# Grouped attention: the value projection computed transposed and turned on TensorE, with the two side PSUM banks renumbered for fifteen uses a trip

A Trainium2 kernel in raw Bass, reviewed for correctness before it was run.

## The reference

~~~python
import numpy as np
import jax
import jax.numpy as jnp
def _softmax(x, axis=-1):
    return jax.nn.softmax(x, axis=axis)
def _gelu(x):
    return jax.nn.gelu(x, approximate=True)
def _silu(x):
    return jax.nn.silu(x)
def _sigmoid(x):
    return jax.nn.sigmoid(x)
def _layernorm(x, axis=-1, eps=1e-05):
    m = jnp.mean(x, axis=axis, keepdims=True)
    v = jnp.var(x, axis=axis, keepdims=True)
    return (x - m) / jnp.sqrt(v + eps)
def _scatter_add(tgt, idx, src, axis=0):
    return tgt.at[idx].add(src)
def _segment_sum(src, seg, n):
    return jax.ops.segment_sum(src, seg, n)
kernel_name = 'mk_sandwich_d2_jaxref_r4_b7c72c'
def setup_inputs(seed: int=0):
    np.random.seed(seed)
    _w = jnp.asarray
    def _L0_attn_setup():
        import jax, jax.numpy as jnp
        import numpy as np
        key = jax.random.key(seed)
        B, C, N = (8, 64, 512)
        x = jax.random.normal(key, (B, C, N), dtype=jnp.float32)
        return {'x': x}
    _L0_attn_in = _L0_attn_setup()
    def _L0_ffn_setup():
        import math
        import jax, jax.numpy as jnp
        import numpy as np
        DIM = 512
        RANK = 8
        B, T = (4, 1024)
        def _orthogonal(key, n):
            a = jax.random.normal(key, (n, n), dtype=jnp.float32)
            q, r = jnp.linalg.qr(a)
            q = q * jnp.sign(jnp.diagonal(r))[None, :]
            return q
        key = jax.random.key(seed)
        kx, kf = jax.random.split(key)
        x = jax.random.normal(kx, (B, T, DIM), dtype=jnp.float32)
        fkeys = jax.random.split(kf, RANK)
        factors = jnp.stack([_orthogonal(fkeys[r], DIM) * (r + 1) ** (-0.5) for r in range(RANK)])
        bias = jnp.zeros((DIM,), dtype=jnp.float32)
        return {'x': x, 'factors': factors, 'bias': bias}
    _L0_ffn_in = _L0_ffn_setup()
    def _L1_attn_setup():
        import jax, jax.numpy as jnp
        import numpy as np
        DIMS = 512
        HEAD_DIM = 64
        NUM_HEADS = DIMS // HEAD_DIM
        GQA_HEADS = 2
        EPS = 1e-08
        key = jax.random.key(seed)
        ks = jax.random.split(key, 6)
        b, s = (2, 512)
        kv_dims = HEAD_DIM * GQA_HEADS
        x = jax.random.normal(ks[0], (b, s, DIMS), dtype=jnp.float32)
        Wq = jax.random.normal(ks[1], (DIMS, DIMS), dtype=jnp.float32) * 0.02
        Wk = jax.random.normal(ks[2], (kv_dims, DIMS), dtype=jnp.float32) * 0.02
        Wv = jax.random.normal(ks[3], (kv_dims, DIMS), dtype=jnp.float32) * 0.02
        Wo = jax.random.normal(ks[4], (DIMS, DIMS), dtype=jnp.float32) * 0.02
        norm_scale = jnp.ones((DIMS,), dtype=jnp.float32)
        split_scale = jnp.full((DIMS,), 0.1, dtype=jnp.float32)
        return {'x': x, 'norm_scale': norm_scale, 'split_scale': split_scale, 'Wq': Wq, 'Wk': Wk, 'Wv': Wv, 'Wo': Wo}
    _L1_attn_in = _L1_attn_setup()
    def _L1_ffn_setup():
        import jax, jax.numpy as jnp
        import numpy as np
        HIDDEN = 512
        INTER = 1408
        B, S = (2, 512)
        def _ternary(key, shape):
            return jax.random.randint(key, shape, -1, 2).astype(jnp.float32)
        key = jax.random.key(seed)
        ks = jax.random.split(key, 7)
        x = jax.random.normal(ks[0], (B, S, HIDDEN), dtype=jnp.float32)
        gate_w = _ternary(ks[1], (INTER, HIDDEN))
        up_w = _ternary(ks[2], (INTER, HIDDEN))
        down_w = _ternary(ks[3], (HIDDEN, INTER))
        gate_s = jax.random.uniform(ks[4], (INTER,), minval=0.01, maxval=0.1, dtype=jnp.float32)
        up_s = jax.random.uniform(ks[5], (INTER,), minval=0.01, maxval=0.1, dtype=jnp.float32)
        down_s = jax.random.uniform(ks[6], (HIDDEN,), minval=0.01, maxval=0.1, dtype=jnp.float32)
        return {'x': x, 'gate_w': gate_w, 'up_w': up_w, 'down_w': down_w, 'gate_s': gate_s, 'up_s': up_s, 'down_s': down_s}
    _L1_ffn_in = _L1_ffn_setup()
    _d = {'L0_attn_x': _L0_attn_in['x'], 'L0_ffn_factors': _L0_ffn_in['factors'], 'L0_ffn_bias': _L0_ffn_in['bias'], 'L1_attn_norm_scale': _L1_attn_in['norm_scale'], 'L1_attn_split_scale': _L1_attn_in['split_scale'], 'L1_attn_Wq': _L1_attn_in['Wq'], 'L1_attn_Wk': _L1_attn_in['Wk'], 'L1_attn_Wv': _L1_attn_in['Wv'], 'L1_attn_Wo': _L1_attn_in['Wo'], 'L1_ffn_gate_w': _L1_ffn_in['gate_w'], 'L1_ffn_up_w': _L1_ffn_in['up_w'], 'L1_ffn_down_w': _L1_ffn_in['down_w'], 'L1_ffn_gate_s': _L1_ffn_in['gate_s'], 'L1_ffn_up_s': _L1_ffn_in['up_s'], 'L1_ffn_down_s': _L1_ffn_in['down_s']}
    _x0 = _d['L0_attn_x']
    _d['L0_attn_x'] = jax.random.normal(jax.random.fold_in(jax.random.key(seed), 1), (8, 512, 512), dtype=_x0.dtype)
    del _x0
    return _d
def reference(L0_attn_x, L0_ffn_factors, L0_ffn_bias, L1_attn_norm_scale, L1_attn_split_scale, L1_attn_Wq, L1_attn_Wk, L1_attn_Wv, L1_attn_Wo, L1_ffn_gate_w, L1_ffn_up_w, L1_ffn_down_w, L1_ffn_gate_s, L1_ffn_up_s, L1_ffn_down_s):
    def _L0_attn_ref(x):
        import jax, jax.numpy as jnp
        import numpy as np
        scores = jnp.einsum('bci,bcj->bij', x, x)
        weights = jax.nn.softmax(scores, axis=-1)
        context = jnp.einsum('bij,bcj->bci', weights, x)
        return context
    def _L0_ffn_ref(x, factors, bias):
        import math
        import jax, jax.numpy as jnp
        import numpy as np
        DIM = 512
        RANK = 8
        B, T = (4, 1024)
        def _orthogonal(key, n):
            a = jax.random.normal(key, (n, n), dtype=jnp.float32)
            q, r = jnp.linalg.qr(a)
            q = q * jnp.sign(jnp.diagonal(r))[None, :]
            return q
        rank = factors.shape[0]
        mixed = jnp.einsum('btd,rde->bte', x, factors)
        mixed = mixed / math.sqrt(rank) + bias
        return mixed
    def _L1_attn_ref(x, norm_scale, split_scale, Wq, Wk, Wv, Wo):
        import jax, jax.numpy as jnp
        import numpy as np
        DIMS = 512
        HEAD_DIM = 64
        NUM_HEADS = DIMS // HEAD_DIM
        GQA_HEADS = 2
        EPS = 1e-08
        b, s, d = x.shape
        H, G, dh = (NUM_HEADS, GQA_HEADS, HEAD_DIM)
        hpg = H // G
        nrm = jnp.linalg.norm(x, axis=-1, keepdims=True) * d ** (-0.5)
        h = norm_scale * x / (nrm + EPS) * split_scale
        q = (h @ Wq.T).reshape(b, s, H, dh)
        k = (h @ Wk.T).reshape(b, s, G, dh)
        v = (h @ Wv.T).reshape(b, s, G, dh)
        q = q.transpose(0, 2, 1, 3).reshape(b, G, hpg, s, dh)
        k = k.transpose(0, 2, 1, 3)
        v = v.transpose(0, 2, 1, 3)
        scores = jnp.einsum('bghsd,bgtd->bghst', q, k) / np.float32(np.sqrt(dh))
        attn = jax.nn.softmax(scores, axis=-1)
        out = jnp.einsum('bghst,bgtd->bghsd', attn, v)
        out = out.reshape(b, H, s, dh).transpose(0, 2, 1, 3).reshape(b, s, H * dh)
        return x + out @ Wo.T
    def _L1_ffn_ref(x, gate_w, up_w, down_w, gate_s, up_s, down_s):
        import jax, jax.numpy as jnp
        import numpy as np
        HIDDEN = 512
        INTER = 1408
        B, S = (2, 512)
        def _ternary(key, shape):
            return jax.random.randint(key, shape, -1, 2).astype(jnp.float32)
        b, s, h = x.shape
        xf = x.reshape(b * s, h)
        g = jnp.einsum('th,ih->ti', xf, gate_w) * gate_s
        u = jnp.einsum('th,ih->ti', xf, up_w) * up_s
        hdn = jax.nn.silu(g) * u
        out = jnp.einsum('ti,hi->th', hdn, down_w) * down_s
        return out.reshape(b, s, -1)
    x = L0_attn_x
    x = x + _layernorm(_L0_attn_ref(_layernorm(x, axis=-1)), axis=-1)
    x = x + _layernorm(_L0_ffn_ref(_layernorm(x, axis=-1), L0_ffn_factors, L0_ffn_bias), axis=-1)
    x = x + _layernorm(_L1_attn_ref(_layernorm(x, axis=-1), L1_attn_norm_scale, L1_attn_split_scale, L1_attn_Wq, L1_attn_Wk, L1_attn_Wv, L1_attn_Wo), axis=-1)
    x = x + _layernorm(_L1_ffn_ref(_layernorm(x, axis=-1), L1_ffn_gate_w, L1_ffn_up_w, L1_ffn_down_w, L1_ffn_gate_s, L1_ffn_up_s, L1_ffn_down_s), axis=-1)
    return x
_drawn_inputs = setup_inputs
def setup_inputs(seed=0):
    import zlib
    import numpy as np
    out = dict(_drawn_inputs(seed))
    spreads = {'L0_ffn_bias': (0.0, 0.1),
     'L1_attn_norm_scale': (1.0, 0.6),
     'L1_attn_split_scale': (0.10000000149011612, 0.6)}
    factors = {'L1_attn_Wq': 8.0, 'L1_attn_Wk': 8.0, 'L1_attn_Wv': 8.0, 'L1_attn_Wo': 8.0}
    for name, (base, spread) in spreads.items():
        noise = np.random.default_rng([zlib.crc32(name.encode()), seed]).standard_normal(out[name].shape)
        drawn = base * np.exp(spread * noise) if base else spread * noise
        out[name] = jnp.asarray(drawn.astype(out[name].dtype))
    for name, factor in factors.items():
        out[name] = (out[name] * factor).astype(out[name].dtype)
    return out
~~~

## The kernel before

This version passed the check below.

Parts that the change does not touch are left out, as marked.

~~~python
from contextlib import ExitStack
import concourse.bass as bass
from concourse import mybir
P = 128
B = 8
N = 512
T = N // P
HEADS = 8
GROUPS = 2
DH = 64
HPG = HEADS // GROUPS
INTER = 1408
IT = INTER // P
RANK = 8
EPS = 1e-5
EPS_RMS = 1e-8
F32 = mybir.dt.float32
F32R = mybir.dt.float32r
I32 = mybir.dt.int32
ALU = mybir.AluOpType
ACT = mybir.ActivationFunctionType
AX = mybir.AxisListType.X
# ... lines 23 to 30 left out
def blocks_of(row):
    return row.rearrange("p (t c) -> p t c", t=T)
def products(nc, out, pairs):
    for n, (lhsT, rhs) in enumerate(pairs):
        last = nc.tensor.matmul(out, lhsT, rhs, start=(n == 0), stop=(n == len(pairs) - 1))
    return last
def wait_alone(eng, s, sem, value):
    eng.wait_ge(sem, value)
    if not isinstance(value, int):
        eng.sem_inc(s.waits_passed, 1)
def over_batches(eng, body):
    body(0, 0, True, False)
# ... lines 43 to 66 left out
class FirstNorm:
    def __init__(self, nc, s, stack, name):
        def sb(what, shape):
            return stack.enter_context(nc.sbuf_tensor(f"{name}_{what}", shape, F32, side="right"))
        def sem(what):
            return s.stack.enter_context(nc.semaphore(f"{name}_{what}"))
# ... lines 73 to 88 left out
def attention_and_map(nc, s, resident, x_in, xt_in, factors, bias, x_out, attention_buffers, following):
    if True:
        def sb(name, shape, dt=F32):
            return resident.enter_context(nc.sbuf_tensor(name, shape, dt))
        def sem(name):
            return s.stack.enter_context(nc.semaphore("a0_" + name))
# ... lines 95 to 134 left out
        score = [s.banks.enter_context(nc.psum_tensor(f"score{i}", [P, N], F32)) for i in range(2)]
        turned = [s.banks.enter_context(nc.psum_tensor(f"turned{i}", [P, N], F32)) for i in range(2)]
        context = [s.banks.enter_context(nc.psum_tensor(f"context{i}", [P, N], F32)) for i in range(T)]
# ... lines 138 to 155 left out
        def map_sem(name):
            return s.stack.enter_context(nc.semaphore("f0_" + name))
# ... lines 158 to 319 left out
        def _(act):
# ... lines 321 to 327 left out
            def copy_upper(b, t):
                act.wait_ge(scored, b * T + t + 1)
                nc.scalar.copy(upper[t][:, :], score[t % 2][:, (t + 1) * P:]).then_inc(copied, 1)
            def exp(b, p, t):
                act.wait_ge(max_ready, b * T + t + 1)
# ... lines 333 to 337 left out
            def hi_of_xt(b, p, t):
                if t % 2 == 0:
                    act.wait_ge(xt_loaded[t // 2], b * 16 + 16)
                if t == 0 and b >= 2:
                    act.wait_ge(ctx_ready, (b - 1) * T)
                nc.scalar.copy(xth[p][:, t, :], xt[:, t, :]).then_inc(xth_ready, 1)
            def hi_of_prob(b, p, g):
                act.wait_ge(turn_ready, b * T + g + 1)
                nc.scalar.copy(pth[p][:, :, block_at(g)], blocks_of(turned[g % 2][:, :])).then_inc(hi_ready, 1)
            def norm(b, t):
                act.wait_ge(oscales, b * 2 + t // 2 + 1)
# ... lines 349 to 364 left out
            def map_hi(b, p, t):
# ... lines 366 to 368 left out
                if t == 0 and b >= 2:
                    act.wait_ge(mix_ready, (b - 1) * T)
                nc.scalar.copy(m_xth[p][:, :, block_at(t)], blocks_of(m_turned[t % 2][:, :])).then_inc(m_hi_ready, 1)
            def map_norm(b, t):
                if t == 0:
# ... lines 374 to 382 left out
            def body(b, p, first, last):
                if last:
                    act.wait_ge(factor_summed, (B - 1) * 16)
                    nc.scalar.copy(mh[:, :, :], s.factor_sum[:, :, :]).then_inc(weights, 1)
                hi_of_xt(b, p, 0)
                hi_of_xt(b, p, 1)
# ... lines 389 to 467 left out
        def _(dve):
# ... lines 469 to 494 left out
            def maximum(b, p, t):
# ... lines 496 to 498 left out
                nc.vector.reduce_max(neg_max[:, p * T + t:p * T + t + 1], score[t % 2][:, :], AX,
                                     negate=True).then_inc(max_ready, 1)
            def inverse(b, p, t):
                dve.wait_ge(exp_ready, b * T + t + 1)
# ... lines 503 to 707 left out
        def _(pe):
            def scores(b, p, t, first):
# ... lines 710 to 719 left out
                for k in range(T):
                    if first and t == 0:
                        pe.wait_ge(xl_ready, k + 1)
                    for l, r in ((xh, xh), (xl, xh), (xh, xl)):
                        own = nc.tensor.matmul(score[t % 2][:, t * P:], l[p][:, k, block_at(t)], r[p][:, k, t * P:],
                                               start=(k == 0 and l is xh and r is xh),
                                               stop=(k == T - 1 and r is xl))
                own.then_inc(scored, 1)
            def turn(b, p, g, first):
                pe.wait_ge(prob_ready, b * T + g + 1)
# ... lines 730 to 800 left out
def prepare(nc, s):
    s.identity = s.stack.enter_context(nc.sbuf_tensor("identity", [P, P], F32))
    s.minus_half = s.stack.enter_context(nc.sbuf_tensor("minus_half", [P, T], F32))
    s.minus_one = s.stack.enter_context(nc.sbuf_tensor("minus_one", [P, T], F32))
    s.eps_rms = s.stack.enter_context(nc.sbuf_tensor("eps_rms", [P, T], F32))
    s.waits_passed = s.stack.enter_context(nc.semaphore("waits_passed"))
    zeroed = s.stack.enter_context(nc.semaphore("identity_zeroed"))
    with nc.Block() as block:
        @block.gpsimd
        def _(pool):
            nc.gpsimd.memset(s.minus_half[:, :], -0.5)
            nc.gpsimd.memset(s.minus_one[:, :], -1.0)
            nc.gpsimd.memset(s.eps_rms[:, :], EPS_RMS)
            nc.gpsimd.memset(s.identity[:, :], 0.0).then_inc(zeroed, 1)
            pool.wait_ge(zeroed, 1)
            nc.gpsimd.affine_select(out=s.identity[:, :], in_=s.identity[:, :], compare_op=ALU.not_equal,
                                    fill=1.0, base=0, pattern=[[-1, P]], channel_multiplier=1)
HALF = (slice(0, DH), slice(DH, P))
UNITS = HEADS * T
TURN_LAG = 4
OUT_LAG = 9
SUM_LAG = OUT_LAG + 2
NAMES = ["q1", "q2", "q3", "h0", "h1", "wo0", "wo1", "h2", "h3", "wo2", "wo3", "k", "v", "q0"]
SPLIT = [name for name in NAMES if name[0] != "w"]
STATS = (0, 1, 2, 2)
SCALES = (3, 4)
H = (5, 6, 10, 11)
CONVERT = (20, 24, 32, 39)
SHARE, SHARE_BESIDE_OUT = 8, 4
def side_schedule():
    shares, end = [], {}
    waiting = [(name, {"h": 1, "v": 3 * T * T}.get(name[0], 3 * T)) for name in NAMES]
    at = 0
    for u in range(UNITS):
        shares.append([])
        room = SHARE_BESIDE_OUT if (u - OUT_LAG) % T < 2 else SHARE
        while waiting and room > 0:
            name, count = waiting[0]
            cost = {"h": 2, "v": 0.5}.get(name[0], 1)
            i = NAMES.index(name)
            earliest = [end[n] + (2 if n[0] == "w" else 3) for n in NAMES[i - 2:i - 1] if n in end]
            earliest += {"wo0": [CONVERT[-1] - UNITS + 2], "k": [end.get("h3", 0) + 3],
                         "h0": [H[0] + 2], "h1": [H[1] + 2]}.get(name, [])
            if at == 0 and earliest and max(earliest) > u:
                break
            step = min(count - at, max(1, int(room / cost)))
            shares[u].append((name, at, at + step, at + step == count))
            room -= step * cost
            at += step
            if at == count:
                end[name] = u
                waiting.pop(0)
                at = 0
    assert not waiting
    return shares, end
SHARES, END = side_schedule()
AHEAD = sum(name[0] in "hkv" or name == "q0" for name in NAMES)
WO = [END[f"wo{t}"] for t in range(T)]
RESIDUAL = [at - 1 for at in WO]
NORM = [WO[-1] + 4 + t for t in range(T)]
ADD = [at + 1 for at in NORM]
def side_at(name):
    return (AHEAD + SPLIT.index(name)) % 2 if name in SPLIT else (AHEAD + NAMES.index(name) + T) % 2
def side_use(b, name):
    if isinstance(b, int) and b <= 0:
        return AHEAD + b * len(SPLIT) + SPLIT.index(name)
    j = NAMES.index(name)
    if isinstance(b, int) and b >= B - 1 and name[0] == "w":
        missing = [n for n in NAMES[:j] if n[0] != "w" and (b == B or n[0] != "q")]
        j -= len(missing) + (AHEAD if b == B else 0)
    return b * len(NAMES) + (AHEAD - T + j)
def side_split(b, name):
    return b * len(SPLIT) + (AHEAD + SPLIT.index(name) + 1)
def side_works(u, first, last, drain):
    return [w for w in SHARES[u] if side_runs(w[0], first, last, drain)]
def side_done(u, first, last, drain, lag):
    return [name for name in NAMES if END[name] + lag == u and side_runs(name, first, last, drain)]
def side_runs(name, first, last, drain):
    if name[0] == "w":
        return not first
    return not drain and (not last or name in ("q1", "q2", "q3"))
def attention_fetch(nc, s, stack, norm_scale, split_scale, wq_t, wk_t, wv_t, wo_t, x_in):
    def sb(name, shape):
        return stack.enter_context(nc.sbuf_tensor("g_" + name, shape, F32, side="right"))
# ... lines 885 to 889 left out
    s.w_loaded = s.stack.enter_context(nc.semaphore("a1_w_loaded"))
    s.x_first_loaded = s.stack.enter_context(nc.semaphore("a1_x_first_loaded"))
    def fetch(sp, when):
        if when == "start":
            for dst, src in ((s.prob[:, :, :], wq_t), (s.total[:, :, :], wo_t),
                             (blocks_of(s.out_sum[:, 0, :]), wk_t), (blocks_of(s.out_sum[:, 1, :]), wv_t)):
                sp.dma_start(dst, src.rearrange("(k p) n -> p k n", p=P)).then_inc(s.w_loaded, 16)
            for dst, src in ((s.feature[:, 0, :], norm_scale), (s.feature[:, 1, :], split_scale)):
                sp.dma_start(dst, src).then_inc(s.w_loaded, 16)
        else:
            sp.dma_start(s.x_pair[:, 0, :, :], rows_of(x_in, 0)).then_inc(s.x_first_loaded, 16)
    return fetch
def attention_tensors(nc, s, stack):
    def sb(name, shape, dt=F32):
        return stack.enter_context(nc.sbuf_tensor("g_" + name, shape, dt))
    g = Shared()
    KV = GROUPS * DH
    g.wqh, g.wql = sb("wqh", [P, T, N], F32R), sb("wql", [P, T, N], F32R)
    g.wkh, g.wkl = sb("wkh", [P, T, KV], F32R), sb("wkl", [P, T, KV], F32R)
    g.wvh, g.wvl = sb("wvh", [P, T, KV], F32R), sb("wvl", [P, T, KV], F32R)
    g.hth, g.htl = sb("hth", [P, T, N], F32R), sb("htl", [P, T, N], F32R)
    g.res = sb("res", [P, T, N])
    g.oh, g.ol = sb("oh", [P, T, N], F32R), sb("ol", [P, T, N], F32R)
    g.h, g.xn = sb("h", [P, 2, N]), sb("xn", [P, 2, N])
    g.kh, g.kl = sb("kh", [P, 2, GROUPS, N], F32R), sb("kl", [P, 2, GROUPS, N], F32R)
    g.v = sb("v", [P, 2, T, GROUPS, 2 * DH], F32R)
    g.q = sb("q", [P, HEADS, N], F32R)
    g.woh, g.wol = sb("woh", [P, T, N], F32R), sb("wol", [P, T, N], F32R)
    g.pth, g.ptl = sb("pth", [P, 2, T, N], F32R), sb("ptl", [P, 2, T, N], F32R)
    g.v_lo_part = sb("v_lo_part", [DH, 2, N])
    g.var, g.power, g.exponents = sb("var", [P, 2, T]), sb("power", [P, 2, T]), sb("exponents", [P, 2, T])
    g.shift = sb("shift", [P, T])
    g.kept = sb("kept", [P, 2, 2, T])
    g.rms, g.inv_rms = sb("rms", [P, T]), sb("inv_rms", [P, T])
    g.hs, g.hshift = sb("hs", [P, T]), sb("hshift", [P, T])
    g.obn, g.omv = sb("obn", [P, T, 6]), sb("omv", [P, T, 2])
    g.ove, g.ors, g.oshift = sb("ove", [P, T]), sb("ors", [P, T]), sb("oshift", [P, T])
    g.neg_max, g.row_sum, g.inv_sum = sb("neg_max", [P, 4]), sb("row_sum", [P, 4]), sb("inv_sum", [P, 4])
    def sem(name):
        return s.stack.enter_context(nc.semaphore("a1_" + name))
    g.features_ready, g.wq_hi, g.wq_lo = sem("features_ready"), sem("wq_hi"), sem("wq_lo")
    g.wkv_hi, g.wkv_lo, g.wo_hi = sem("wkv_hi"), sem("wkv_lo"), sem("wo_hi")
    return g
def grouped_attention(nc, s, x_in, x_out, fetch, norm_in, following):
    if True:
        def sem(name):
            return s.stack.enter_context(nc.semaphore("a1_" + name))
        own, rest = s.g, s.first_map
        wqh, wql, wkh, wkl, wvh, wvl = own.wqh, own.wql, own.wkh, own.wkl, own.wvh, own.wvl
        woh, wol, hth, htl, res, h, q = own.woh, own.wol, own.hth, own.htl, own.res, own.h, own.q
        kh, kl, v, pth, ptl, oh, ol = own.kh, own.kl, own.v, own.pth, own.ptl, own.oh, own.ol
        v_lo_part, xn = own.v_lo_part, own.xn
        x, prob, total, out_sum, feature = s.x_pair, s.prob, s.total, s.out_sum, s.feature
        bn, mv = norm_in.bn, norm_in.mv
        var, power, exponents = own.var, own.power, own.exponents
        shift, kept, rms, inv_rms, hs, hshift = own.shift, own.kept, own.rms, own.inv_rms, own.hs, own.hshift
        obn, omv, ove, ors, oshift = own.obn, own.omv, own.ove, own.ors, own.oshift
        neg_max, row_sum, inv_sum = own.neg_max, own.row_sum, own.inv_sum
        score, turned, output, side = s.score, s.turned, s.output, s.side
        x_loaded = [s.x_first_loaded, sem("x_loaded1")]
        res_loaded, stored = sem("res_loaded"), sem("stored")
        s.attended_stored = stored
        own_bn, stats, pool_step, scales = norm_in.own_bn, norm_in.stats, sem("pool_step"), sem("scales")
        h_ready, kept_ready, exponents_set = sem("h_ready"), sem("kept_ready"), sem("exponents_set")
        side_ready, side_hi, side_free = sem("side_ready"), sem("side_hi"), sem("side_free")
        scored, max_ready, exp_ready = sem("scored"), sem("max_ready"), sem("exp_ready")
        inv_ready, prob_ready = sem("inv_ready"), sem("prob_ready")
# ... lines 957 to 998 left out
        def _(pool):
            pool.sem_inc(added, T)
            pool.sem_inc(ol_ready, T)
            def scales_of(b, p, part):
                at = b * 6
                if part == 0:
                    if not is_first(b):
                        pool.wait_ge(h_ready, b * T)
                        pool.wait_ge(kept_ready, b)
                        if not isinstance(b, int):
                            pool.sem_inc(s.waits_passed, 1)
                    wait_alone(pool, s, stats, b + 1)
                    nc.gpsimd.tensor_scalar(var[:, 0, :], mv[:, :, 1], EPS, None, ALU.add)
# ... lines 1012 to 1069 left out
            rest.pool_end()
            pool.wait_ge(own.wo_hi, 1)
            nc.gpsimd.tensor_tensor(wol[:, :, :], total[:, :, :], woh[:, :, :].bitcast(F32), ALU.subtract)
            def step(b, p, u, first, last, drain):
# ... lines 1074 to 1092 left out
            def body(b, p, first, last):
                for u in range(UNITS):
                    step(b, p, u, first, last, False)
            written_out(body)
            for u in range(WO[-1] + 3):
                if u == WO[1]:
                    following.row_scales(nc, s, pool)
                step(B, 0, u, False, True, True)
        @block.scalar
        def _(act):
            def h_of(b, p, t):
                if t == 0:
                    act.wait_ge(scales, b + 1)
                nc.scalar.activation(h[:, t % 2, :], x[:, p, t, :], ACT.Identity, bias=hshift[:, t:t + 1],
                                     scale=hs[:, t:t + 1]).then_inc(h_ready, 1)
            def hi_of(b, p, name):
                act.wait_ge(side_ready, side_use(b, name) + 1)
                src = side[side_at(name)]
                if name[0] == "h":
                    t = int(name[1])
                    last = nc.scalar.copy(hth[:, :, t * P:(t + 1) * P], blocks_of(src[:, :]))
                elif name[0] == "q":
                    m = int(name[1])
                    for e, half in enumerate(HALF):
                        last = nc.scalar.copy(q[half, 2 * m + e, :], src[half, :])
                elif name == "k":
                    for g in range(GROUPS):
                        for half in HALF:
                            last = nc.scalar.copy(kh[half, 1 - p, g, :], src[HALF[g], :])
                else:
                    last = nc.scalar.copy(v[:, 1 - p, :, :, 0:DH],
                                          src[:, :].rearrange("p (t g d) -> p t g d", t=T, g=GROUPS))
                last.then_inc(side_hi, 1)
            def repeat_k_lo(b, p):
                act.wait_ge(side_free, side_use(b, "k") + 1)
                for g in range(GROUPS):
                    last = nc.scalar.copy(kl[HALF[1 - g], 1 - p, g, :], kl[HALF[g], 1 - p, g, :].bitcast(F32))
                last.then_inc(k_repeated, 1)
            def exp(g, u, first):
# ... lines 1132 to 1137 left out
            def v_lo_of(head, hd):
                act.wait_ge(out_ready, head + 1)
                nc.scalar.copy(v_lo_part[:, hd % 2, :], output[hd % 2][HALF[1], :]).then_inc(part_ready, 1)
            def norm(b, t):
                if t == 0:
# ... lines 1143 to 1150 left out
            for t in range(2):
                hi_of(-1, 1, f"h{t}")
                h_of(0, 0, t + 2)
            rest.norm(B - 2, 0)
            hi_of(-1, 1, "h2")
            rest.norm(B - 2, 1)
            hi_of(-1, 1, "h3")
            rest.norm(B - 2, 2)
            rest.norm(B - 2, 3)
            act.wait_ge(rest.turn_ready, B * T)
            hi_of(-1, 1, "k")
            act.wait_ge(rest.mix_ready, (B - 1) * T)
            hi_of(-1, 1, "v")
            hi_of(-1, 1, "q0")
            repeat_k_lo(-1, 1)
            act.wait_ge(rest.mix_ready, B * T)
            nc.scalar.copy(woh[:, :, :], total[:, :, :]).then_inc(own.wo_hi, 1)
            for t in range(T):
                rest.norm(B - 1, t)
            def step(b, p, u, first, last, drain):
                g = b * UNITS + u
                turn_u = u - TURN_LAG
                if not (first and turn_u < 0) and not (drain and turn_u >= 0):
                    if turn_u % T == 0 and not (first and turn_u < 2 * T):
                        act.wait_ge(out_ready, b * HEADS + turn_u // T - 1)
                    act.wait_ge(turn_ready, g - TURN_LAG + 1)
                    at = turn_u % T
                    nc.scalar.copy(pth[:, (turn_u // T) % 2, :, at * P:(at + 1) * P],
                                   blocks_of(turned[turn_u % 2][:, :])).then_inc(hi_ready, 1)
                for name in side_done(u, first, last, drain, 1):
                    if name in SPLIT:
                        hi_of(b, p, name)
                if not drain:
                    exp(g, u, first)
# ... lines 1185 to 1200 left out
        def _(dve):
# ... lines 1202 to 1208 left out
                    last.then_inc(own_bn, 1)
                    if not is_first(b):
                        dve.wait_ge(scales, b)
                    wait_alone(dve, s, own_bn, b + 1)
                    for t in range(T):
                        last = nc.vector.bn_aggr(mv[:, t, :], bn[:, t, :])
                    last.then_inc(stats, 1)
            def lo_of(b, p, name):
                dve.wait_ge(side_hi, side_split(b, name))
                src = side[side_at(name)]
                if name[0] == "h":
                    cols = slice(int(name[1]) * P, (int(name[1]) + 1) * P)
                    last = nc.vector.tensor_tensor(htl[:, :, cols], blocks_of(src[:, :]),
                                                   hth[:, :, cols].bitcast(F32), ALU.subtract)
                elif name[0] == "q":
                    m = int(name[1])
                    for e, half in enumerate(HALF):
                        last = nc.vector.tensor_tensor(q[HALF[1 - e], 2 * m + e, :], src[half, :],
                                                       q[half, 2 * m + e, :].bitcast(F32), ALU.subtract)
                elif name == "k":
                    for g in range(GROUPS):
                        last = nc.vector.tensor_tensor(kl[HALF[g], 1 - p, g, :], src[HALF[g], :],
                                                       kh[HALF[g], 1 - p, g, :].bitcast(F32), ALU.subtract)
                else:
                    last = nc.vector.tensor_tensor(v[:, 1 - p, :, :, DH:],
                                                   src[:, :].rearrange("p (t g d) -> p t g d", t=T, g=GROUPS),
                                                   v[:, 1 - p, :, :, 0:DH].bitcast(F32), ALU.subtract)
                last.then_inc(side_free, 1)
            def total_of(b, use, t):
                dve.wait_ge(side_ready, use + 1)
                dve.wait_ge(xn_ready, b * T + t + 1)
                dve.wait_ge(added, b * T + t + 1)
                nc.vector.tensor_tensor(total[:, t, :], side[side_at(f"wo{t}")][:, :], xn[:, t % 2, :],
                                        ALU.add).then_inc(total_ready, 1)
                dve.wait_ge(total_ready, b * T + t + 1 + 2)
                nc.vector.bn_stats(obn[:, t, :], total[:, t, :]).then_inc(side_free, 1)
                if t == T - 1:
                    wait_alone(dve, s, side_free, use + 1)
                    for t in range(T):
                        last = nc.vector.bn_aggr(omv[:, t, :], obn[:, t, :])
                    last.then_inc(ostats, 1)
            def sum_of(b, hd):
# ... lines 1251 to 1254 left out
                nc.vector.tensor_tensor(out_sum[HALF[hd % 2], m % T, :], output[hd % 2][HALF[0], :],
                                        v_lo_part[:, hd % 2, :], ALU.add).then_inc(sum_ready, 1)
            def hi_of_output(b, m):
                dve.wait_ge(sum_ready, b * HEADS + 2 * m + 2)
# ... lines 1259 to 1261 left out
            def mixed_of(t):
                rest.mixed_of(B - 1, t)
                rest.tile_output_stats(B - 1, t)
            dve.sem_inc(total_ready, 2)
            dve.wait_ge(s.mixed_stored[4], 16)
            lo_of(-1, 1, "h0")
            lo_of(-1, 1, "h1")
            mixed_of(0)
            lo_of(-1, 1, "h2")
            lo_of(-1, 1, "h3")
            mixed_of(1)
            mixed_of(2)
            lo_of(-1, 1, "k")
            lo_of(-1, 1, "v")
            lo_of(-1, 1, "q0")
            mixed_of(3)
            rest.output_stats(B - 1)
            for t in range(T):
                rest.last_add(t)
            def step(b, p, u, first, last, drain):
                g = b * UNITS + u
                if not drain:
                    dve.wait_ge(scored, g + 1)
                    at = u % 4
                    nc.vector.reduce_max(neg_max[:, at:at + 1], score[u % 2][:, :], AX,
                                         negate=True).then_inc(max_ready, 1)
                if (u > 0 or not first) and (not drain or u == 0):
                    at = (u - 1) % 4
                    dve.wait_ge(exp_ready, g)
                    nc.vector.reciprocal(inv_sum[:, at:at + 1], row_sum[:, at:at + 1]).then_inc(inv_ready, 1)
                for name in side_done(u, first, last, drain, 2):
                    if name in SPLIT:
                        lo_of(b, p, name)
                turn_u = u - TURN_LAG
                if not (first and turn_u < 0) and not (drain and turn_u >= 0):
# ... lines 1297 to 1299 left out
                    nc.vector.tensor_tensor(ptl[:, at, :, cols], blocks_of(turned[turn_u % 2][:, :]),
                                            pth[:, at, :, cols].bitcast(F32), ALU.subtract).then_inc(lo_ready, 1)
                for name in side_done(u, first, last, drain, 1):
                    if name not in SPLIT:
# ... lines 1304 to 1320 left out
            for u in range(WO[-1] + 2):
                if u == WO[0]:
                    dve.wait_ge(s.ffn_x_loaded, 16)
                    following.statistics(nc, dve, [x[:, 0, t, :] for t in range(T)])
                step(B, 0, u, False, True, True)
            for t in range(T):
                dve.wait_ge(normed_ready, (B - 1) * T + t + 1)
                nc.vector.tensor_tensor(res[:, t, :], res[:, t, :], total[:, t, :], ALU.add).then_inc(last_added, 1)
        @block.tensor
        def _(pe):
            def side_bank(use):
                if not (isinstance(use, int) and use < 2):
                    pe.wait_ge(side_free, use - 1)
            def turn_h(b, use, t):
                side_bank(use)
                pe.wait_ge(h_ready, b * T + t + 1)
                for k in range(T):
                    cols = slice(k * P, (k + 1) * P)
                    last = nc.tensor.transpose(side[side_at(f"h{t}")][:, cols], h[:, t % 2, cols], s.identity[:, :])
                last.then_inc(side_ready, 1)
            def split(lh, ll, rh, rl):
                return ((lh, rh), (ll, rh), (lh, rl))
            def side_share(b, name, start, end, done):
                use, out = side_use(b, name), side[side_at(name)]
                if name[0] == "h":
                    return turn_h(b + 1, use, int(name[1]))
                if start == 0:
                    side_bank(use)
                if name == "k" and start == 0:
                    pe.wait_ge(side_free, side_use(b, "h3") + 1)
                if name == "wo0" and start == 0:
                    pe.wait_ge(ol_ready, (b + 1) * T)
                for m in range(start, end):
                    k, n, bank_cols = m // 3 % T, m % 3, slice(0, N)
                    if name == "v":
                        cols = bank_cols = slice(m // (3 * T) * P, (m // (3 * T) + 1) * P)
                        pairs = split(hth[:, k, cols], htl[:, k, cols], wvh[:, k, :], wvl[:, k, :])
                    elif name == "k":
                        pairs = split(wkh[:, k, :], wkl[:, k, :], hth[:, k, :], htl[:, k, :])
                    else:
                        cols = slice(int(name[-1]) * P, (int(name[-1]) + 1) * P)
                        pairs = (split(wqh[:, k, cols], wql[:, k, cols], hth[:, k, :], htl[:, k, :])
                                 if name[0] == "q" else
                                 split(oh[:, k, cols], ol[:, k, cols], woh[:, k, :], wol[:, k, :]))
                    last = nc.tensor.matmul(out[:, bank_cols], *pairs[n], start=(k == 0 and n == 0),
                                            stop=(k == T - 1 and n == 2))
                if done:
                    last.then_inc(side_ready, 1)
            def last_mix(t):
                rest.mixes(B - 1, (B - 1) % 2, t)
            pe.wait_ge(rest.ctx_normed, B * T)
            turn_h(0, 0, 0)
            turn_h(0, 1, 1)
            last_mix(0)
            turn_h(0, 2, 2)
            turn_h(0, 3, 3)
            last_mix(1)
            last_mix(2)
            pe.wait_ge(own.wkv_lo, T)
            side_share(-1, "k", 0, 3 * T, True)
            side_share(-1, "v", 0, 3 * T * T, True)
            pe.wait_ge(own.wq_lo, T)
            side_share(-1, "q0", 0, 3 * T, True)
            last_mix(3)
            pe.wait_ge(rest.lo_ready, B * T)
            def step(b, p, u, first, last, drain):
                g = b * UNITS + u
                turn_u = u - TURN_LAG
                if not (first and turn_u < 0) and not (drain and turn_u >= 0):
                    pe.wait_ge(prob_ready, g - TURN_LAG + 1)
                    if first and turn_u < 2:
                        pe.wait_ge(rest.mixed_ready, (B - 1) * T + turn_u + 1)
                    if not (first and turn_u < 2):
                        pe.wait_ge(lo_ready, g - TURN_LAG - 1)
                    for k in range(T):
                        cols = slice(k * P, (k + 1) * P)
                        mm = nc.tensor.transpose(turned[turn_u % 2][:, cols], prob[:, turn_u % 4, cols],
                                                 s.identity[:, :])
                    mm.then_inc(turn_ready, 1)
                if not drain:
                    hd, row = u // T, u % T
                    if u == 0:
                        pe.wait_ge(side_free, side_use(b, "q1"))
                        pe.wait_ge(k_repeated, b + 1)
                    elif u % (2 * T) == 0:
                        pe.wait_ge(side_free, side_use(b, f"q{u // (2 * T)}") + 1)
                    if not (first and u < 2):
                        pe.wait_ge(exp_ready, g - 1)
                    lhsT = q[:, hd, row * P:(row + 1) * P]
                    products(nc, score[u % 2][:, :], [(lhsT, kh[:, p, hd // HPG, :]), (lhsT, kl[:, p, hd // HPG, :])]
                             ).then_inc(scored, 1)
                out_u = u - OUT_LAG
                if out_u % T < 2 and not (first and out_u < 0) and not (drain and out_u >= 0):
# ... lines 1414 to 1418 left out
                    for t in (out_u % T * 2, out_u % T * 2 + 1):
                        lhsT = v[:, p if out_u >= 0 else 1 - p, t, hd % HEADS // HPG, :]
                        nc.tensor.matmul(output[hd % 2][:, :], lhsT, pth[:, hd % 2, t, :],
                                         start=(t == 0), stop=False)
# ... lines 1423 to 1434 left out
INNER_PAIRS = IT + T // 2
# ... lines 1436 to 1439 left out
def ffn_fetch(nc, s, gate_t, up_t, down_t, x_in):
    s.ffn_x_loaded = s.stack.enter_context(nc.semaphore("f1_x_first_loaded"))
    s.ffn_raw_loaded = s.stack.enter_context(nc.semaphore("f1_raw_first_loaded"))
    def fetch(sp):
        sp.dma_start(s.x_pair[:, 0, :, :], rows_of(x_in, 0)).then_inc(s.ffn_x_loaded, 16)
        for j, src in enumerate((gate_t, up_t, down_t)):
            sp.dma_start(s.x_pair[:, 1, j, :], src[0, :, :]).then_inc(s.ffn_raw_loaded, 16)
    return fetch
def gated_ffn(nc, s, gate_t, up_t, down_t, gate_s, up_s, down_s, x_in, out, norm_in):
    with ExitStack() as ctx:
        def sb(name, shape, dt=F32):
            return ctx.enter_context(nc.sbuf_tensor("f_" + name, shape, dt))
        def sem(name):
            return s.stack.enter_context(nc.semaphore("f1_" + name))
        def bank(name):
            return ctx.enter_context(nc.psum_tensor("f_" + name, [P, N], F32))
# ... lines 1456 to 1490 left out
        def _(sp):
            sp.wait_ge(s.attended_stored, (B + 1) * 16)
            for dst, src in ((inner_scale[:, 0, :], gate_s), (inner_scale[:, 1, :], up_s),
                             (down_scale[:, :], down_s.partition_broadcast(P))):
                sp.dma_start(dst, src).then_inc(scale_loaded, 16)
            for i in range(1, IT):
                if i >= 2:
                    sp.wait_ge(wl_ready, i - 1)
                for j, src in enumerate((gate_t, up_t, down_t)):
                    sp.dma_start(raw[i % 2][:, j, :], src[i, :, :]).then_inc(raw_loaded[i % 2], 16)
            sp.wait_ge(wl_ready, IT)
            sp.dma_start(x[:, 1, :, :], rows_of(x_in, 1)).then_inc(x_loaded[1], 16)
# ... lines 1503 to 1553 left out
        def _(act):
# ... lines 1555 to 1583 left out
            def body(b, p, first, last):
                for i in range(IT):
                    if first:
                        act.wait_ge(raw_loaded[i % 2], (i // 2 + 1) * 48)
                        nc.scalar.copy(wh[:, i, :, :], raw[i % 2]).then_inc(wh_ready, 1)
                    silu_of(b, p, i, first)
                    if 2 <= i < 2 + T and not first:
# ... lines 1591 to 1599 left out
        def _(dve):
# ... lines 1601 to 1613 left out
            def lo_of_xt(b, t, at):
                dve.wait_ge(th_ready, b * T + t + 1)
                cols = slice(t * P, (t + 1) * P)
                nc.vector.tensor_tensor(xtl[:, :, cols], blocks_of(inner[at][:, :]),
                                        xth[:, :, cols].bitcast(F32), ALU.subtract).then_inc(tl_ready, 1)
            def hidden_of(b, p, i, first):
                dve.wait_ge(up_ready, b * IT + i + 1)
# ... lines 1621 to 1687 left out
        def _(pe):
# ... lines 1689 to 1696 left out
            def inner_of(b, p, i, first, with_lo):
# ... lines 1698 to 1703 left out
                for j, done in ((0, gate_ready), (1, up_ready)):
                    pairs = []
                    for k in range(T):
                        cols = slice(k * P, (k + 1) * P)
                        pairs += [(wh[:, i, j, cols], xth[:, k, :]), (wh[:, i, j, cols], xtl[:, k, :])]
                        if with_lo:
                            pairs.append((wl[:, i, j, cols], xth[:, k, :]))
                    products(nc, inner[pair_at(p, i) + j][:, :], pairs).then_inc(done, 1)
            def down_of(b, p, i, first, with_lo):
                pe.wait_ge(hl_ready, b * IT + i + 1)
# ... lines 1714 to 1747 left out
def four_blocks(nc, x_in, xt_in, factors, bias, norm_scale, split_scale, wq_t, wk_t, wv_t, wo_t,
                gate_t, up_t, down_t, gate_s, up_s, down_s, out):
    x_mixed = nc.dram_tensor("x_mixed", [B, N, N], F32).ap()
    x_attended = nc.dram_tensor("x_attended", [B, N, N], F32).ap()
    with ExitStack() as stack:
# ... lines 1753 to 1757 left out
        with ExitStack() as tensors, ExitStack() as started, ExitStack() as banks, nc.Block() as s.block:
            s.banks = banks
            def attention_buffers():
                s.x_pair = stack.enter_context(nc.sbuf_tensor("x_pair", [P, 2, T, N], F32, side="right"))
# ... lines 1762 to 1769 left out
def kernel(L0_attn_x, L0_ffn_factors, L0_ffn_bias, L1_attn_norm_scale, L1_attn_split_scale,
# ... lines 1771 to 1789 left out
    args = [nc.dram_tensor(name, a.shape, F32, kind="ExternalInput").ap() for name, a in arrays.items()]
    out = nc.dram_tensor("out", (B, N, N), F32, kind="ExternalOutput")
# ... lines 1792 to 1795 left out
~~~

## The change

The value projection used 48 narrow matmuls with 128 output columns. It is now computed like K, as 12 matmuls of 512 columns giving V transposed ("vt"). ScalarE copies that result to `v_turned`, and four TensorE transposes in a new side use ("v") restore the token-major layout. A trip now has fifteen side uses, an odd number, so the bank follows from the use number. The prologue, the schedule and the wait before the first scores are adapted to the new order.

~~~diff
--- before.py
+++ after.py
@@ -819,28 +819,28 @@
 UNITS = HEADS * T
 TURN_LAG = 4
 OUT_LAG = 9
 SUM_LAG = OUT_LAG + 2
-NAMES = ["q1", "q2", "q3", "h0", "h1", "wo0", "wo1", "h2", "h3", "wo2", "wo3", "k", "v", "q0"]
+NAMES = ["q1", "q2", "q3", "h0", "h1", "wo0", "wo1", "h2", "h3", "wo2", "wo3", "k", "vt", "q0", "v"]
 SPLIT = [name for name in NAMES if name[0] != "w"]
 STATS = (0, 1, 2, 2)
 SCALES = (3, 4)
 H = (5, 6, 10, 11)
 CONVERT = (20, 24, 32, 39)
 SHARE, SHARE_BESIDE_OUT = 8, 4
 def side_schedule():
     shares, end = [], {}
-    waiting = [(name, {"h": 1, "v": 3 * T * T}.get(name[0], 3 * T)) for name in NAMES]
+    waiting = [(name, 1 if name[0] == "h" or name == "v" else 3 * T) for name in NAMES]
     at = 0
     for u in range(UNITS):
         shares.append([])
         room = SHARE_BESIDE_OUT if (u - OUT_LAG) % T < 2 else SHARE
         while waiting and room > 0:
             name, count = waiting[0]
-            cost = {"h": 2, "v": 0.5}.get(name[0], 1)
+            cost = 2 if name[0] == "h" or name == "v" else 1
             i = NAMES.index(name)
             earliest = [end[n] + (2 if n[0] == "w" else 3) for n in NAMES[i - 2:i - 1] if n in end]
-            earliest += {"wo0": [CONVERT[-1] - UNITS + 2], "k": [end.get("h3", 0) + 3],
+            earliest += {"wo0": [CONVERT[-1] - UNITS + 2], "k": [end.get("h3", 0) + 3], "v": [end.get("vt", 0) + 3],
                          "h0": [H[0] + 2], "h1": [H[1] + 2]}.get(name, [])
             if at == 0 and earliest and max(earliest) > u:
                 break
             step = min(count - at, max(1, int(room / cost)))
@@ -858,10 +858,10 @@
 WO = [END[f"wo{t}"] for t in range(T)]
 RESIDUAL = [at - 1 for at in WO]
 NORM = [WO[-1] + 4 + t for t in range(T)]
 ADD = [at + 1 for at in NORM]
-def side_at(name):
-    return (AHEAD + SPLIT.index(name)) % 2 if name in SPLIT else (AHEAD + NAMES.index(name) + T) % 2
+def side_at(b, name):
+    return side_use(b, name) % 2
 def side_use(b, name):
     if isinstance(b, int) and b <= 0:
         return AHEAD + b * len(SPLIT) + SPLIT.index(name)
     j = NAMES.index(name)
@@ -916,8 +916,9 @@
     g.q = sb("q", [P, HEADS, N], F32R)
     g.woh, g.wol = sb("woh", [P, T, N], F32R), sb("wol", [P, T, N], F32R)
     g.pth, g.ptl = sb("pth", [P, 2, T, N], F32R), sb("ptl", [P, 2, T, N], F32R)
     g.v_lo_part = sb("v_lo_part", [DH, 2, N])
+    g.v_turned = sb("v_turned", [P, N])
     g.var, g.power, g.exponents = sb("var", [P, 2, T]), sb("power", [P, 2, T]), sb("exponents", [P, 2, T])
     g.shift = sb("shift", [P, T])
     g.kept = sb("kept", [P, 2, 2, T])
     g.rms, g.inv_rms = sb("rms", [P, T]), sb("inv_rms", [P, T])
@@ -937,9 +938,9 @@
         own, rest = s.g, s.first_map
         wqh, wql, wkh, wkl, wvh, wvl = own.wqh, own.wql, own.wkh, own.wkl, own.wvh, own.wvl
         woh, wol, hth, htl, res, h, q = own.woh, own.wol, own.hth, own.htl, own.res, own.h, own.q
         kh, kl, v, pth, ptl, oh, ol = own.kh, own.kl, own.v, own.pth, own.ptl, own.oh, own.ol
-        v_lo_part, xn = own.v_lo_part, own.xn
+        v_lo_part, xn, v_turned = own.v_lo_part, own.xn, own.v_turned
         x, prob, total, out_sum, feature = s.x_pair, s.prob, s.total, s.out_sum, s.feature
         bn, mv = norm_in.bn, norm_in.mv
         var, power, exponents = own.var, own.power, own.exponents
         shift, kept, rms, inv_rms, hs, hshift = own.shift, own.kept, own.rms, own.inv_rms, own.hs, own.hshift
@@ -1106,9 +1107,9 @@
                 nc.scalar.activation(h[:, t % 2, :], x[:, p, t, :], ACT.Identity, bias=hshift[:, t:t + 1],
                                      scale=hs[:, t:t + 1]).then_inc(h_ready, 1)
             def hi_of(b, p, name):
                 act.wait_ge(side_ready, side_use(b, name) + 1)
-                src = side[side_at(name)]
+                src = side[side_at(b, name)]
                 if name[0] == "h":
                     t = int(name[1])
                     last = nc.scalar.copy(hth[:, :, t * P:(t + 1) * P], blocks_of(src[:, :]))
                 elif name[0] == "q":
@@ -1118,8 +1119,10 @@
                 elif name == "k":
                     for g in range(GROUPS):
                         for half in HALF:
                             last = nc.scalar.copy(kh[half, 1 - p, g, :], src[HALF[g], :])
+                elif name == "vt":
+                    last = nc.scalar.copy(v_turned[:, :], src[:, :])
                 else:
                     last = nc.scalar.copy(v[:, 1 - p, :, :, 0:DH],
                                           src[:, :].rearrange("p (t g d) -> p t g d", t=T, g=GROUPS))
                 last.then_inc(side_hi, 1)
@@ -1159,11 +1162,12 @@
             rest.norm(B - 2, 3)
             act.wait_ge(rest.turn_ready, B * T)
             hi_of(-1, 1, "k")
             act.wait_ge(rest.mix_ready, (B - 1) * T)
+            hi_of(-1, 1, "vt")
+            repeat_k_lo(-1, 1)
+            hi_of(-1, 1, "q0")
             hi_of(-1, 1, "v")
-            hi_of(-1, 1, "q0")
-            repeat_k_lo(-1, 1)
             act.wait_ge(rest.mix_ready, B * T)
             nc.scalar.copy(woh[:, :, :], total[:, :, :]).then_inc(own.wo_hi, 1)
             for t in range(T):
                 rest.norm(B - 1, t)
@@ -1214,9 +1218,12 @@
                         last = nc.vector.bn_aggr(mv[:, t, :], bn[:, t, :])
                     last.then_inc(stats, 1)
             def lo_of(b, p, name):
                 dve.wait_ge(side_hi, side_split(b, name))
-                src = side[side_at(name)]
+                if name == "vt":
+                    dve.sem_inc(side_free, 1)
+                    return
+                src = side[side_at(b, name)]
                 if name[0] == "h":
                     cols = slice(int(name[1]) * P, (int(name[1]) + 1) * P)
                     last = nc.vector.tensor_tensor(htl[:, :, cols], blocks_of(src[:, :]),
                                                    hth[:, :, cols].bitcast(F32), ALU.subtract)
@@ -1237,9 +1244,9 @@
             def total_of(b, use, t):
                 dve.wait_ge(side_ready, use + 1)
                 dve.wait_ge(xn_ready, b * T + t + 1)
                 dve.wait_ge(added, b * T + t + 1)
-                nc.vector.tensor_tensor(total[:, t, :], side[side_at(f"wo{t}")][:, :], xn[:, t % 2, :],
+                nc.vector.tensor_tensor(total[:, t, :], side[use % 2][:, :], xn[:, t % 2, :],
                                         ALU.add).then_inc(total_ready, 1)
                 dve.wait_ge(total_ready, b * T + t + 1 + 2)
                 nc.vector.bn_stats(obn[:, t, :], total[:, t, :]).then_inc(side_free, 1)
                 if t == T - 1:
@@ -1271,10 +1278,11 @@
             lo_of(-1, 1, "h3")
             mixed_of(1)
             mixed_of(2)
             lo_of(-1, 1, "k")
+            lo_of(-1, 1, "vt")
+            lo_of(-1, 1, "q0")
             lo_of(-1, 1, "v")
-            lo_of(-1, 1, "q0")
             mixed_of(3)
             rest.output_stats(B - 1)
             for t in range(T):
                 rest.last_add(t)
@@ -1335,35 +1343,42 @@
                 side_bank(use)
                 pe.wait_ge(h_ready, b * T + t + 1)
                 for k in range(T):
                     cols = slice(k * P, (k + 1) * P)
-                    last = nc.tensor.transpose(side[side_at(f"h{t}")][:, cols], h[:, t % 2, cols], s.identity[:, :])
+                    last = nc.tensor.transpose(side[use % 2][:, cols], h[:, t % 2, cols], s.identity[:, :])
+                last.then_inc(side_ready, 1)
+            def turn_v(b, use):
+                side_bank(use)
+                pe.wait_ge(side_hi, side_split(b, "vt"))
+                for t in range(T):
+                    cols = slice(t * P, (t + 1) * P)
+                    last = nc.tensor.transpose(side[use % 2][:, cols], v_turned[:, cols], s.identity[:, :])
                 last.then_inc(side_ready, 1)
             def split(lh, ll, rh, rl):
                 return ((lh, rh), (ll, rh), (lh, rl))
             def side_share(b, name, start, end, done):
-                use, out = side_use(b, name), side[side_at(name)]
+                use, out = side_use(b, name), side[side_at(b, name)]
                 if name[0] == "h":
                     return turn_h(b + 1, use, int(name[1]))
+                if name == "v":
+                    return turn_v(b, use)
                 if start == 0:
                     side_bank(use)
                 if name == "k" and start == 0:
                     pe.wait_ge(side_free, side_use(b, "h3") + 1)
                 if name == "wo0" and start == 0:
                     pe.wait_ge(ol_ready, (b + 1) * T)
                 for m in range(start, end):
-                    k, n, bank_cols = m // 3 % T, m % 3, slice(0, N)
-                    if name == "v":
-                        cols = bank_cols = slice(m // (3 * T) * P, (m // (3 * T) + 1) * P)
-                        pairs = split(hth[:, k, cols], htl[:, k, cols], wvh[:, k, :], wvl[:, k, :])
-                    elif name == "k":
-                        pairs = split(wkh[:, k, :], wkl[:, k, :], hth[:, k, :], htl[:, k, :])
+                    k, n = m // 3, m % 3
+                    if name in ("k", "vt"):
+                        wh, wl = (wkh, wkl) if name == "k" else (wvh, wvl)
+                        pairs = split(wh[:, k, :], wl[:, k, :], hth[:, k, :], htl[:, k, :])
                     else:
                         cols = slice(int(name[-1]) * P, (int(name[-1]) + 1) * P)
                         pairs = (split(wqh[:, k, cols], wql[:, k, cols], hth[:, k, :], htl[:, k, :])
                                  if name[0] == "q" else
                                  split(oh[:, k, cols], ol[:, k, cols], woh[:, k, :], wol[:, k, :]))
-                    last = nc.tensor.matmul(out[:, bank_cols], *pairs[n], start=(k == 0 and n == 0),
+                    last = nc.tensor.matmul(out[:, :], *pairs[n], start=(k == 0 and n == 0),
                                             stop=(k == T - 1 and n == 2))
                 if done:
                     last.then_inc(side_ready, 1)
             def last_mix(t):
@@ -1377,11 +1392,12 @@
             last_mix(1)
             last_mix(2)
             pe.wait_ge(own.wkv_lo, T)
             side_share(-1, "k", 0, 3 * T, True)
-            side_share(-1, "v", 0, 3 * T * T, True)
+            side_share(-1, "vt", 0, 3 * T, True)
             pe.wait_ge(own.wq_lo, T)
             side_share(-1, "q0", 0, 3 * T, True)
+            side_share(-1, "v", 0, 1, True)
             last_mix(3)
             pe.wait_ge(rest.lo_ready, B * T)
             def step(b, p, u, first, last, drain):
                 g = b * UNITS + u
@@ -1399,9 +1415,9 @@
                     mm.then_inc(turn_ready, 1)
                 if not drain:
                     hd, row = u // T, u % T
                     if u == 0:
-                        pe.wait_ge(side_free, side_use(b, "q1"))
+                        pe.wait_ge(side_free, side_use(b - 1, "q0") + 1)
                         pe.wait_ge(k_repeated, b + 1)
                     elif u % (2 * T) == 0:
                         pe.wait_ge(side_free, side_use(b, f"q{u // (2 * T)}") + 1)
                     if not (first and u < 2):
~~~

## The check

The check is the build for the chip, then a run in the instruction-level simulator with its race detector on. The run must end, and the outputs must be finite and agree with the reference within bounds. The ways it can end:

A. it passes
B. a data race: two accesses to the same memory (SBUF, PSUM or DRAM) that nothing orders, a PSUM bank conflict among them
C. a semaphore race: a wait that different increments can meet, or an increment or clear that is not ordered with a wait and can change what the wait sees
D. deadlock or hang: instructions wait on each other for ever, whether the build finds the cycle, the simulator stops, or the run times out
E. NaN or inf turns up in an output or on the way
F. wrong values: finite, but they differ from the reference by more than the check allows
G. a read of memory that was never written or still holds another tile's data, or an access out of bounds
H. the build refuses the kernel: no space, an operand or instruction that the hardware rules do not allow, or a check of the builder such as low-precision accumulation
I. the chip stops the program with an error

## The review, before the run

**Schedule and numbering.** `side_schedule` worked by hand gives END: q1 1, q2 3, q3 5, h0 7, h1 8, wo0 11, wo1 13, h2 14, h3 15, wo2 19, wo3 20, k 23, vt 24, q0 27, v 28. The hi copy (lag 1) and lo step (lag 2) of `v` fall at 29 and 30, inside the 32 units.

AHEAD is 8 and SPLIT has 11 names. Prologue uses are h0..h3 = 0..3, k 4, vt 5, q0 6, v 7. Batch 0 covers 8..18, batch 1 starts at 19, batch 7 covers 109..115 and the drain starts at 116. There is no gap or repeat.

**Bank parity.** Fifteen uses make parity depend on `b`. Every visible user takes `side_use(b, name) % 2` or `use % 2`, so writer and readers agree. This needs an integer `b`. `written_out(body)` suggests that, but its definition is not shown.

**Layout and numerics.** `vt` is [kv, tokens]. Transposing block t into columns t*128.. gives `p (t g d)`, which the unchanged `v` copy expects. The start flag is set once, at k=0 and n=0, for a 512-column group. The fp32 transposes match those of `h`.

**v_turned.**
- Read after write: `pe.wait_ge(side_hi, side_split(b, "vt"))` is 6 in the prologue, the sixth ScalarE increment.
- Write after read: the next `vt` copy waits for a later `side_ready`, which TensorE signals after the old transposes.

**Relaxed wait at u == 0.** `side_use(b - 1, "q0") + 1` no longer covers `v`. The first read of the new `v` is at u=9. The u=8 wait for q1's `side_free` comes after v's increment, so this is safe.

**Deadlock.** In the prologue, TensorE's `turn_v` needs the ScalarE `vt` copy and the VectorE release. Neither needs anything later from TensorE. In the steady loop, TensorE at u=28 needs ScalarE at u=25 and VectorE at u=26. No cycle found.

**Space.** The visible `g_` tensors take about 164 KiB. `x_pair`, `prob`, `total` and `out_sum` appear to take about 40 KiB on the right. `v_turned` adds 2 KiB against roughly 208 KiB, so it is tight but probably fits.

The new tensor also moves the small statistics tensors by 2 KiB. The prologue's waits on `rest.turn_ready` and `rest.mix_ready` suggest these addresses overlay first-block buffers, so an overlay race cannot be excluded.

**Least trusted: the release of `vt`.** `lo_of` now does `dve.wait_ge(side_hi, ...)`, then `dve.sem_inc(side_free, 1)`, with no VectorE datapath instruction. Every other in-sequence `side_free` increment rides on a completing `tensor_tensor` or `bn_stats`.

The Trainium skill's PSUM page says a sequencer-only instruction waits only for earlier instructions to be dispatched, so its increment is no completion signal. The preceding increment is k's, attached to its second `tensor_tensor`. The wait on `side_hi` proves that ScalarE copied `vt`. It does not prove that VectorE finished k.

With numbers: h0..h3 bring `side_free` to 4. Either k's completion or the `vt` `sem_inc` can make it 5. Two waits ask for exactly 5:
- `repeat_k_lo`: `act.wait_ge(side_free, side_use(b, "k") + 1)`, which then reads `kl`.
- `side_bank(6)` for q0, which then overwrites the bank k's subtraction reads.

The same pair recurs each trip (k at u=25, vt at u=26), and no wait there covers k's completion. The prologue timing is close: k's two PSUM subtractions can outlast ScalarE's single `vt` copy.

The earlier `sem_inc` calls on waited semaphores (`added`, `ol_ready`, `total_ready`) come before that engine's own increments, so they are no precedent. The kernel's same-engine waits, such as the `total_ready` wait before `bn_stats`, suggest that program order alone is not treated as completion. The remaining doubt is whether the detector orders `sem_inc` behind earlier VectorE completions.

Chances: A 36%, B 13%, C 37%, D 3%, E 1%, F 2%, G 1%, H 7%, I 0%.

Forecast: C

## The result

The version failed with a semaphore race.

~~~text
SemaphoreRace: Activation (I-5040) waits for semaphore $192 a1_side_free >= 5, which can be met by DVE (I-6861) (incremented it to 5) and also by DVE (I-6863) (incremented it to 6): on hardware the wait may pass after either.
~~~

## The repair

A later version passed the same check. Against the failing version:

~~~diff
--- before.py
+++ after.py
@@ -1214,18 +1214,19 @@
                     if not is_first(b):
                         dve.wait_ge(scales, b)
                     wait_alone(dve, s, own_bn, b + 1)
                     for t in range(T):
                         last = nc.vector.bn_aggr(mv[:, t, :], bn[:, t, :])
                     last.then_inc(stats, 1)
             def lo_of(b, p, name):
                 dve.wait_ge(side_hi, side_split(b, name))
                 if name == "vt":
+                    dve.wait_ge(side_free, side_use(b, name))
                     dve.sem_inc(side_free, 1)
                     return
                 src = side[side_at(b, name)]
                 if name[0] == "h":
                     cols = slice(int(name[1]) * P, (int(name[1]) + 1) * P)
                     last = nc.vector.tensor_tensor(htl[:, :, cols], blocks_of(src[:, :]),
                                                    hth[:, :, cols].bitcast(F32), ALU.subtract)
                 elif name[0] == "q":
                     m = int(name[1])
~~~

## Why

The fault is the release of the new side use `vt` in `lo_of`:

`dve.wait_ge(side_hi, side_split(b, name))`
`if name == "vt":`
`dve.sem_inc(side_free, 1)`

`side_free` counts released uses of the side banks, and waiters read it as an ordered count. Reaching `use + 1` should mean that every use up to that one is finished. Every other increment shown hangs on a VectorE data instruction of its use, through `last.then_inc(side_free, 1)` or the `bn_stats` in `total_of`. The `vt` release hangs on no data instruction. It is a bare semaphore instruction, and the one wait before it in `lo_of` proves that ScalarE has copied `vt`.

**The arithmetic.** `SPLIT` has eleven names and `AHEAD` is 8. In the prologue, h0 to h3 are uses 0 to 3, `k` is use 4 and `vt` is use 5.
- The four h releases bring `side_free` to 4.
- `k`'s release, on its second `tensor_tensor`, brings it to 5.
- `vt`'s bare increment brings it to 6.

The waiter is `repeat_k_lo(-1, 1)`. Its `act.wait_ge(side_free, side_use(b, "k") + 1)` is a wait for 4 + 1 = 5. It is the only ScalarE wait on `side_free` in the code shown, so it fits `I-5040`.

On VectorE, `lo_of(-1, 1, "k")` is followed at once by `lo_of(-1, 1, "vt")`. Between `k`'s last subtraction and the bare increment stands one instruction, the wait on `side_hi`. That fits `I-6861` and `I-6863`.

In the simulated run `k` came first and made 5, then `vt` made 6. Nothing ordered the two. The wait on `side_hi` proves ScalarE's progress and says nothing of VectorE's own subtraction. If the bare increment lands first, the count goes from 4 to 5 without `k`, and the wait passes. Hence "can be met by DVE (I-6861)" and "also by DVE (I-6863)".

**The repair** adds one line before the increment:

`dve.wait_ge(side_free, side_use(b, name))`

In the prologue this is a wait for 5, so `k`'s completion must have counted before `vt` may add its own. The value 5 can then come only from `k`, and 6 only from `vt`. The same expression gives the right count in later trips, because use numbers and releases both run without gaps: for batch 0 it is 16, the number of uses before that `vt`.

This cures the fault. It adds the missing order and does not merely change what the checker sees. It is also the form that `total_of` already uses in `wait_alone(dve, s, side_free, use + 1)`. The repair shown has no other line, so the schedule, the bank parity, `v_turned` and the space needed no change to pass.

**Not settled.** The tool names one wait. TensorE's `side_bank(6)` before `q0` also asks for 5, and the same `k`/`vt` pair recurs in every trip but the last. Whether those would also have been reported was not run.

## On a chip

Probably yes, though no chip run is shown. The Trainium skill's PSUM page says that a sequencer-only instruction waits for earlier work to be dispatched, not completed, so the bare increment could land while `k`'s subtraction is still running. By the code, ScalarE could then read `kl` before it is written and give wrong low parts of K, and TensorE could overwrite the bank that VectorE still reads (uses 4 and 6 share one).

## The review in hindsight

The review was right and named the mechanism. The deciding step was to ask what the `vt` release rides on: "The wait on `side_hi` proves that ScalarE copied `vt`. It does not prove that VectorE finished k." It then counted `side_free` to 5 and named the wait in `repeat_k_lo` that the tool reported.

The flaw is the confidence. It gave C 37% against 36% for a pass, holding open "whether the detector orders `sem_inc` behind earlier VectorE completions". The code had more evidence of the same kind as the `total_ready` wait it cited. In `total_of`, `wait_alone(dve, s, side_free, use + 1)` has VectorE wait on this very semaphore for an increment of its own before `bn_aggr`, so the code did not treat VectorE program order as completion. That alone does not show how the detector treats a `sem_inc`.

The suspicions about space and overlaid addresses were left open; the repaired version, which changes neither, passed.

## What to carry to other kernels

When a step of a counted protocol loses its data instruction, check what its increment now rides on. With no wait for their completion and no explicit drain before it, a bare semaphore increment is not a completion signal for the engine's earlier data instructions, so it can take the count that belongs to the previous step. Compare every wait for that previous value, and have the engine wait for the count so far before it adds its own. A wait on another engine's semaphore does not supply that order unless that engine's increment itself came after the earlier step's completion.
